# A change to a kernel

A Trainium2 kernel in raw Bass. Each change is traced through the code before it is run; then its result is given, and at the end why.

## The inputs

From the reference program:

~~~python
kernel_name = 'mk_seq_preln_d2_jaxref_r8_7814f9'
~~~

The reference program's inputs, by name, type and shape:

~~~text
L0_attn_x: float32 [8, 512, 128]
L0_attn_w: float32 [384, 128]
L0_attn_w_out: float32 [128, 128]
L0_ffn_router_w: float32 [8, 128]
L0_ffn_w1: float32 [8, 128, 512]
L0_ffn_b1: float32 [8, 512]
L0_ffn_w2: float32 [8, 512, 128]
L0_ffn_b2: float32 [8, 128]
L1_attn_w_attn: float32 [128, 144]
L1_attn_w_proj: float32 [128, 128]
L1_ffn_w_freq_real: float32 [128, 128]
L1_ffn_w_freq_imag: float32 [128, 128]
L1_ffn_bias: float32 [128]
~~~

## The kernel

This version passes the check below. Parts that the changes do not touch are left out, as marked.

~~~python
from contextlib import ExitStack
import concourse.bass as bass
from concourse import mybir
F32 = mybir.dt.float32
BF16 = mybir.dt.bfloat16
U32 = mybir.dt.uint32
I32 = mybir.dt.int32
ALU = mybir.AluOpType
ACT = mybir.ActivationFunctionType
AX = mybir.AxisListType
P = 128
HEADS = 16
EPS = 1e-5
NEG = -1.0e30
LEAST = -3.0e38
PARTS = 3
class Signal:
    START = 1
    def __init__(self, sem, per, step=1):
        self.sem, self.per, self.step = sem, per, step
    def at(self, turn, nth):
        return turn * (self.per * self.step) + (nth * self.step + self.START)
    def total(self, raised):
        return raised + self.START
def build(nc, x_in, w_qkv, w_out, router_w, w1, b1, w2, b2, w_attn, w_proj, wf_re, wf_im, f_bias,
          consts, out, layout):
    B, T, D = x_in.shape
    E, _, H = w1.shape
    NT = T // P
    L = D // HEADS
    CAP = max(1, int(T * 2.0 / E) + 1)
    HC = H // P
    SCALE = float(L) ** -0.5
    BE = B * E
    GC = 344
    assert CAP == P + 1 and D == P and E * CAP == 3 * GC and BE == 64
    QR = PARTS * PARTS * L
    NQ = HEADS // 4
    with ExitStack() as ctx:
        def sb(name, shape, dt=F32):
            return ctx.enter_context(nc.sbuf_tensor(name, shape, dt))
        made = []
        def signal(name, per=1, step=1):
            made.append(Signal(ctx.enter_context(nc.semaphore(name)), per, step))
            return made[-1]
        def psum(name, banks):
            return ctx.enter_context(nc.psum_tensor(name, [P, 512 * banks], F32))
        bank = {i: psum(f"bank{i}", 1) for i in (0, 1, 2, 7)}
        wide, wide2 = psum("wide", 2), psum("wide2", 2)
        bank[5], bank[6] = wide2[:, 0:512], wide2[:, 512:1024]
        x_sb = sb("x_sb", [P, B, NT, D])
# ... lines 52 to 55 left out
        ident, tri, ones = const("ident"), const("tri"), const("ones")
# ... lines 57 to 75 left out
        wa_sb = sb("wa_sb", [P, D + 2 * L])
        wp_sb = sb("wp_sb", [P, D])
        wf_sb = sb("wf_sb", [P, 2, D])
        fb_sb = sb("fb_sb", [P, D])
        a12 = sb("a12", [P, 2, D])
# ... lines 81 to 87 stand in the diff
        sd = sb("sd", [P, B, NT])
        rstd = sb("rstd", [P, B, NT])
        shift1 = sb("shift1", [P, B, NT])
        xln = sb("xln", [P, NT, D])
        xT = sb("xT", [P, T])
        passed = signal("waits_passed")
        def waits_end(engine):
            engine.sem_inc(passed.sem, 1)
# ... lines 96 to 99 left out
        def scratch(name, shape, dt=F32):
            return stage[0].enter_context(nc.sbuf_tensor(name, shape, dt))
# ... lines 102 to 110 left out
        s_zero = signal("unused_rows_zeroed")
        s_shift = signal("ln1_shift")
# ... lines 113 to 195 left out
        class LayerNorm:
# ... lines 197 to 218 left out
            def dve_var_eps(self, dve, turns):
                dve.wait_ge(self.mv.sem, self.mv.total(turns))
                nc.vector.tensor_scalar(sd[:, :, :], mv[:, :, :, 1], EPS, None, ALU.add).then_inc(self.ve.sem, 1)
            def dve_inverse(self, dve):
                dve.wait_ge(self.sd.sem, self.sd.total(self.nth))
                nc.vector.reciprocal(rstd[:, :, :], sd[:, :, :]).then_inc(self.rstd.sem, 1)
                dve.wait_ge(self.rstd.sem, self.rstd.total(self.nth))
            def act_std(self, act):
# ... lines 227 to 236 stand in the diff
        a_qkv, a_qv, a_kx, a_kxe = A("qkv_psum", NT), A("qv", NT), A("exp_k", NT), A("exp_k_eps")
        a_qmax, a_qc, a_qe, a_qsum = A("q_max"), A("q_shifted"), A("q_exp"), A("q_sum")
        a_kn, a_den, a_rden, a_qs = A("k_norm_psum"), A("denominator"), A("denominator_inverse"), A("q_soft")
# ... lines 240 to 254 left out
        kv = scratch("kv", [P, 2, HEADS * L * L])
# ... lines 256 to 313 left out
        def dve_lin_turn(dve, b, par, tail=True, front=True):
# ... lines 315 to 358 left out
        def act_lin_kx_qv(act, b, par, k, first=False):
# ... lines 360 to 380 left out
        def act_lin_turn(act, b, par, tail=True, front=True, ahead=True):
# ... lines 382 to 429 left out
        def pool_lin_outer(pool, b, par, k, first=False):
# ... lines 431 to 442 left out
        def pool_lin_turn(pool, b, par, front=True):
# ... lines 444 to 464 left out
        def pe_lin_xT(pe, b, first=False):
# ... lines 466 to 479 left out
        def pe_lin_key_sums(pe, b, par, first=False):
# ... lines 481 to 523 left out
        def pe_lin_project(pe, b, last=False):
# ... lines 525 to 536 left out
        def pe_lin_turn(pe, b, par, tail=True, front=True):
# ... lines 538 to 590 left out
        first = scratch("first", [P, BE])
# ... lines 592 to 723 left out
        BY_PE = (5, 6, 7)
        BY_DMA = tuple(b for b in range(B) if b not in BY_PE)
        count = lambda name: ctx.enter_context(nc.semaphore("moe_" + name))
# ... lines 727 to 745 left out
        place = scratch("place", [P, len(BY_PE), T])
# ... lines 747 to 885 left out
        def moe_act(act):
            for q in range(PHASES):
                e, half = divmod(q, 2)
                for c in range(HC):
# ... lines 890 to 892 left out
                    nc.scalar.activation(hT[:, half, c, :], psH[(HC * q + c) % 3], ACT.Gelu,
                                         bias=b1T[:, e * HC + c:e * HC + c + 1]).then_inc(m_h, 1)
# ... lines 895 to 979 left out
        def moe_pe(pe):
# ... lines 981 to 994 left out
                    pe_moe_output(pe, p, i)
            for b in BY_PE:
# ... lines 997 to 1011 stand in the diff
        q_sp, q_p, q_pc = Q("scores_psum", NX), Q("exp", NX), Q("exp_causal", NX)
        q_av, q_o = Q("values_summed", NQ * NT), Q("o", NQ)
# ... lines 1014 to 1027 stand in the diff
        mT = scratch("mT", [PARTS * HEADS, T], BF16)
        pexp = scratch("pexp", [P, 4, 2, T])
        oT = scratch("oT", [P, NQ, T])
        rd = scratch("rd", [P, 2, HEADS])
        y2 = scratch("y2", [P, NT, D])
        y2T = scratch("y2T", [P, T])
        mask_qk = scratch("mask_qk", [P, T])
# ... lines 1035 to 1074 stand in the diff
                if n:
                    dve.wait_ge(sig.sem, sig.at(b, n))
                if n % 2 == 0:
# ... lines 1078 to 1110 stand in the diff
                if n == 0:
                    dve.wait_ge(q_mpart.sem, q_mpart.at(b, 0))
                dve.wait_ge(q_smp.sem, q_smp.at(b, n + 1))
                if n >= 4:
                    dve.wait_ge(q_mx.sem, q_mx.at(b, n - 3))
                elif b:
                    dve.wait_ge(q_mx.sem, q_mx.at(b - 1, NM - 3 + n))
# ... lines 1118 to 1126 stand in the diff
            dve.wait_ge(q_neg.sem, q_neg.at(b, 1))
            dve.wait_ge(q_mTp.sem, q_mTp.at(b, 0))
            split(dve, q_mpart, b, mx[:, :, :], mx[:, :, :], [mp[:, :, n, :] for n in range(PARTS)])
# ... lines 1130 to 1146 stand in the diff
                                    ALU.add).then_inc(q_x.sem, 1)
# ... lines 1148 to 1266 stand in the diff
                act.wait_ge(q_sp.sem, q_sp.at(b, n + 1))
                act.wait_ge(q_av.sem, q_av.at(b, step - 1 if step >= 2 else 0))
                nc.scalar.activation(pexp[:, n % 4, :, 0:w],
                                     psE[n % 2][:, :].rearrange("p (h t) -> p h t", h=2)[:, :, 0:w],
                                     ACT.Exp, scale=SCALE).then_inc(q_p.sem, 1)
        def act_quad(act, b, qd):
            act.wait_ge(q_av.sem, q_av.at(b, (qd + 1) * NT))
            act.wait_ge(q_oTp.sem, q_oTp.at(b, 0))
            nc.scalar.activation(oT[:, qd, :], psO[:, :], ACT.Copy).then_inc(q_o.sem, 1)
        def act_yT(act, b):
# ... lines 1277 to 1287 stand in the diff
                    act_quad(act, b, s // NT - 1)
# ... lines 1289 to 1414 stand in the diff
                for hh in range(2):
                    h = 4 * qd + 2 * half + hh
                    at = psE[half][:, hh * 512:hh * 512 + w]
# ... lines 1418 to 1424 stand in the diff
            if j == 0:
# ... lines 1426 to 1445 stand in the diff
                ins = nc.tensor.transpose(psM2[0][:, k * P:(k + 1) * P], y2[:, k, :], ident)
            ins.then_inc(q_yTp.sem, 1)
        def pe_project(pe, b):
            pe.wait_ge(q_yT.sem, q_yT.at(b, 1))
            for k in range(NT):
# ... lines 1451 to 1516 stand in the diff
        f_xln, f_xTp, f_xT, f_yp, f_b, f_x, f_out = (F("xln", NT), F("xT_psum"), F("xT"), F("y_psum"), F("biased"),
                                                     F("x_updated"), F("stored", 1, 16))
# ... lines 1519 to 1522 left out
        def dve_filter_xln(dve, b, par):
            for k in range(NT):
                nc.vector.tensor_scalar(fx[:, par, k, :], x_sb[:, b, k, :], mv[:, b, k, 0:1],
                                        rstd[:, b, k:k + 1], ALU.subtract, ALU.mult).then_inc(f_xln.sem, 1)
# ... lines 1527 to 1586 left out
        def _(sp):
# ... lines 1588 to 1594 left out
        def _(act):
# ... lines 1596 to 1611 left out
        def _(pe):
# ... lines 1613 to 1616 left out
            moe_pe(pe)
            mqa_pe(pe)
# ... lines 1619 to 1625 stand in the diff
                if i % 2 == 0:
                    dve.wait_ge(s_x[i // 2].sem, s_x[i // 2].total(16 * B // 2))
# ... lines 1628 to 1631 left out
            nc.vector.scalar_tensor_tensor(out=shift1[:, :, :], in0=mv[:, :, :, 0], scalar=-1.0, in1=rstd[:, :, :],
                                           op0=ALU.mult, op1=ALU.mult).then_inc(s_shift.sem, 1)
# ... lines 1634 to 1643 left out
        def _(pool):
# ... lines 1645 to 1670 left out
    layout, at = {}, 0
# ... lines 1672 to 1679 left out
def kernel(**inputs):
# ... lines 1681 to 1689 left out
    for name, a in arrays.items():
        args.append(nc.dram_tensor(name, a.shape, mybir.dt.from_np(a.dtype), kind="ExternalInput").ap())
# ... lines 1692 to 1695 left out
~~~

## The check

Each version is built for the chip and then run in the instruction-level simulator with its race detector on. The run must end, and the outputs must be finite and agree with the reference within bounds. A version can fail by a data race, a semaphore race, a deadlock, NaN or inf, wrong values, a read of memory that it has not written, or a refusal by the build. The simulator fills memory that was never written with NaN and refuses most reads of bytes that still belong to an earlier tile.

## Change 1, to the kernel above

~~~diff
--- before.py
+++ after.py
@@ -81,7 +81,7 @@
         m_sb = sb("m_sb", [P, D])
         ident_bf = sb("ident_bf", [P, P], BF16)
         rest_l = sb("rest_l", [BE, T])
-        kTm = sb("kTm", [P, T], BF16)
+        kTm = sb("kTm", [P, 2, T], BF16)
         qT = sb("qT", [P, 2, HEADS, T], BF16)
         st6 = sb("st6", [P, 2, NT, 6])
         mv = sb("mv", [P, B, NT, 2])
@@ -227,10 +227,6 @@
                 act_preset(act, ACT.Sqrt)
                 act.wait_ge(self.ve.sem, self.ve.total(self.nth))
                 nc.scalar.activation(sd[:, :, :], sd[:, :, :], ACT.Sqrt).then_inc(self.sd.sem, 1)
-        def normalise(s_xln, i):
-            for k in range(NT):
-                nc.vector.tensor_scalar(xln[:, k, :], x_sb[:, i, k, :], mv[:, i, k, 0:1],
-                                                   rstd[:, i, k:k + 1], ALU.subtract, ALU.mult).then_inc(s_xln.sem, 1)
         ln1, ln2, ln3, ln4 = (LayerNorm(f"ln{n}", n) for n in range(1, 5))
         A = lambda name, per=1: signal("lin_" + name, per)
         a_xln, a_xTp, a_xT = A("xln", NT), A("xT_psum"), A("xT")
@@ -997,15 +993,18 @@
                 pe_moe_scatter(pe, E - 1, b)
         Q = lambda name, per=1, step=1: signal("mqa_" + name, per, step)
         q_init = Q("buffers_set")
-        q_xln, q_xTp, q_xT, q_qkvp, q_qkv = Q("xln", NT), Q("xT_psum"), Q("xT"), Q("qkv_psum", 2), Q("qkv", 2)
-        q_kpart, q_qpart, q_v, q_kx, q_qx = Q("k_parts", 5), Q("q_parts", 5), Q("v"), Q("k_slots", PARTS), Q("q_slots", NT * (PARTS - 1))
+        q_xln, q_xTp, q_xT, q_qp = Q("xln", NT), Q("xT_psum"), Q("xT"), Q("q_psum")
+        q_kvp, q_kv, q_kpart, q_qpart = Q("kv_psum"), Q("kv"), Q("k_parts", 5), Q("q_parts", 5)
+        q_v, q_kx = Q("v"), Q("k_slots", PARTS)
         q_kTp, q_kTm, q_kTe = Q("kT_psum"), Q("kT_for_max"), Q("kT_for_exp")
-        q_qx0 = Q("q_slots_first_part", NT)
-        NU = HEADS // 2
-        q_qTp, q_qT = Q("qT_psum", 2 * NT), Q("qT", 2 * NT)
-        max_units = [(k, h, n) for k in range(NT) for n in (max(1, 4 // (k + 1) if k != 2 else 1),)
-                     for h in range(0, HEADS, n)]
+        q_row = [Q(f"q_rows_of_quad_{qd}", PARTS * PARTS, 16) for qd in range(NQ)]
+        max_units = []
+        for h0 in range(0, HEADS, 4):
+            for k in range(NT):
+                nh = max(1, 4 // (k + 1) if k != 2 else 1)
+                max_units += [(k, h, nh) for h in range(h0, h0 + 4, nh)]
         NM = len(max_units)
+        PER_QUAD = NM // NQ
         q_smp, q_mx, q_neg, q_mpart = Q("max_scores_psum", NM), Q("max", NM), Q("neg_max"), Q("neg_max_parts", 5)
         q_mTp, q_mT, q_mrow = Q("neg_max_T_psum"), Q("neg_max_T"), Q("shift_rows", PARTS, 16)
         NX = NQ * NT * 2
@@ -1014,14 +1013,14 @@
         q_oTp, q_rd, q_y = Q("o_back_psum", NT), Q("sum_inverse", NT), Q("y", NT)
         q_yTp, q_yT, q_prp, q_x = Q("yT_psum"), Q("yT"), Q("projected_psum"), Q("x_updated")
         new_stage()
-        qkv = scratch("qkv", [P, NT, D + 2 * L])
+        wq2 = scratch("wq2", [P, D])
+        kv2 = scratch("kv2", [P, NT, 2 * L])
         kp = scratch("kp", [P, PARTS, NT, L], BF16)
         k_rest = scratch("k_rest", [P, NT, L])
-        qp = scratch("qp", [P, PARTS, NT, D], BF16)
-        q_rest = scratch("q_rest", [P, NT, D])
+        qp = scratch("qp", [P, PARTS, T], BF16)
+        q_rest = scratch("q_rest", [P, T])
         vx = scratch("vx", [P, 2, NT, 32])
         kx3 = scratch("kx3", [P, NT, PARTS, PARTS, L], BF16)
-        qx3 = scratch("qx3", [P, NT, HEADS, PARTS, PARTS, L], BF16)
         kTe = scratch("kTe", [P, 2, T], BF16)
         mx = scratch("mx", [P, NT, HEADS])
         mp = scratch("mp", [P, NT, PARTS, HEADS], BF16)
@@ -1035,40 +1034,32 @@
         masked = scratch("masked", [P, 4, T])
         causal_qk, shift_rows = const("causal_qk"), const("shift_rows")
         psM4 = (bank[1], bank[2], bank[7], wide[:, 0:512])
-        psM2, psE, psO = (bank[1], bank[2]), (wide, wide2), bank[7]
+        psA, psM2, psE, psO = bank[0], (bank[1], bank[2]), (wide, wide2), bank[7]
         STEPS = NQ * NT
-        XLN_STEP, XT_STEP, QKV_STEPS, SPLIT_STEP, SLOT_STEP = 1, 5, (6, 7), 8, 11
-        SPLIT_IN_STEP = 4
-        MAX_STEPS = range(2, 14)
-        max_in, at_unit = {}, 0
-        for s in MAX_STEPS:
-            count = -(-(NM - at_unit) // (MAX_STEPS[-1] + 1 - s))
-            max_in[s] = range(at_unit, at_unit + count)
-            at_unit += count
-        assert at_unit == NM and count <= 4
-        NM_EARLY = sum(k < 2 for k, _, _ in max_units)
-        YT_STEP, PROJECT_STEP = 0, 1
-        SHIFT_T_STEP = STEPS - 1
-        rotation, place_in_turn, last_in = [bank[1], bank[2]], [], {}
-        for n in range(NM):
-            if n == max_in[QKV_STEPS[-1] + 2][0]:
-                rotation.append(bank[0])
-            at = rotation.pop(0)
-            rotation.append(at)
-            place_in_turn.append((at, last_in.get(id(at), -1)))
-            last_in[id(at)] = n
-        place_at_start = [(psM4[n % len(psM4)], n - len(psM4)) for n in range(NM)]
-        def max_unit(s, n):
-            return max_in.get(s, ())[n:n + 1]
-        def qT_unit(s, half):
-            return (s + 2,) if half == 0 and s + 2 < 2 * NT else ()
+        XLN_STEPS, XT_STEP, Q_STEP, KV_STEP, K_SPLIT_STEP, SLOT_STEP, KT_STEP = (0, 1), 3, 4, 6, 7, 8, 9
+        Q_SPLIT_STEPS = (5, 6)
+        YT_STEP, PROJECT_STEP, RESIDUAL_STEP = 1, 2, 3
+        KTE_STEP, V_STEP = 1, 1
+        SHIFT_STEP, SHIFT_T_STEP = 13, 14
+        PLACES = "ABCD"
+        max_in = {}
+        at_unit = 0
+        for s, count in enumerate((2, 2, 3, 1, 5, 4, 3, 1, 5, 4, 3, 1, 6, 4, 0, 0)):
+            for i, spot in enumerate(PLACES):
+                n = count // 4 + (("BDAC".index(spot)) < count % 4)
+                max_in[s, spot] = range(at_unit, at_unit + n)
+                at_unit += n
+        assert at_unit == NM
+        place_in_turn, last_in = [], {}
+        for (s, spot), units in max_in.items():
+            for n in units:
+                banks = (0,) if s < 2 else (0, 1) if s == 2 else (1, 2) if s <= KT_STEP else (1, 2, 0)
+                i = min(banks, key=lambda i: last_in.get(i, -1))
+                place_in_turn.append((i, last_in.get(i, -1), i == 0 and s > KT_STEP))
+                last_in[i] = n
+        LAST_BEFORE_XT = max(n for n, (i, _, late) in enumerate(place_in_turn) if i == 0 and not late)
         def fill_k_slots(ops, n):
             return ops(kx3[:, :, :, n, :], kp[:, n].unsqueeze(2).broadcast_to([P, NT, PARTS, L]))
-        def fill_q_slots(ops, k, n):
-            return ops(qx3[:, k, :, n, :, :], qp[:, n, k].rearrange("p (h l) -> p h l", l=L).unsqueeze(2)
-                       .broadcast_to([P, HEADS, PARTS, L]))
-        def act_copy(out, in_):
-            return nc.scalar.activation(out, in_, ACT.Copy)
         def split(dve, sig, b, whole, rest, parts, ops=range(2 * PARTS - 1)):
             for n in ops:
                 part = parts[n // 2]
@@ -1078,33 +1069,28 @@
                     nc.vector.tensor_copy(part, whole if n == 0 else rest).then_inc(sig.sem, 1)
                 else:
                     nc.vector.tensor_tensor(rest, whole if n == 1 else rest, part, ALU.subtract).then_inc(sig.sem, 1)
-        def dve_xln(dve, b):
-            dve.wait_ge(q_xTp.sem, q_xTp.at(b, 0))
-            normalise(q_xln, b)
         def dve_k_parts(dve, b, ops=range(5)):
-            dve.wait_ge(q_qkv.sem, q_qkv.at(b, 2))
+            dve.wait_ge(q_kv.sem, q_kv.at(b, 1))
             dve.wait_ge(q_kx.sem, q_kx.at(b, 0))
-            split(dve, q_kpart, b, qkv[:, :, D:D + L], k_rest[:, :, :], [kp[:, n] for n in range(PARTS)], ops)
+            split(dve, q_kpart, b, kv2[:, :, 0:L], k_rest[:, :, :], [kp[:, n] for n in range(PARTS)], ops)
         def dve_k_slots(dve, b):
             dve.wait_ge(q_kpart.sem, q_kpart.at(b, 5))
             dve.wait_ge(q_kTp.sem, q_kTp.at(b, 0))
             for n in range(PARTS):
                 fill_k_slots(nc.vector.tensor_copy, n).then_inc(q_kx.sem, 1)
-        def dve_q_parts(dve, b, ops=range(5)):
-            dve.wait_ge(q_qkv.sem, q_qkv.at(b, 2))
-            dve.wait_ge(q_qx.sem, q_qx.at(b, 0))
-            split(dve, q_qpart, b, qkv[:, :, 0:D], q_rest[:, :, :], [qp[:, n] for n in range(PARTS)], ops)
-        def dve_v(dve, b, par, first):
-            dve.wait_ge(q_qkv.sem, q_qkv.at(b, 2))
-            if not first:
+        def dve_q_parts(dve, b, ops=range(1, 5)):
+            split(dve, q_qpart, b, psA[:, :], q_rest[:, :], [qp[:, n] for n in range(PARTS)], ops)
+        def dve_v(dve, b, par):
+            dve.wait_ge(q_kv.sem, q_kv.at(b, 1))
+            if b:
                 dve.wait_ge(q_av.sem, q_av.at(b - 1, 0))
-            nc.vector.tensor_copy(vx[:, par, :, 0:L], qkv[:, :, D + L:D + 2 * L]).then_inc(q_v.sem, 1)
-        def dve_keys(dve, b, par):
-            dve.wait_ge(q_kTp.sem, q_kTp.at(b, 1))
-            src = bank[0][:, :].bitcast(BF16)[0:QR, 0:T]
-            nc.vector.tensor_copy(kTm[0:QR, :], src).then_inc(q_kTm.sem, 1)
-            nc.vector.tensor_copy(kTe[0:QR, par, :], src).then_inc(q_kTe.sem, 1)
-        def dve_max(dve, b, units, places):
+            nc.vector.tensor_copy(vx[:, par, :, 0:L], kv2[:, :, L:2 * L]).then_inc(q_v.sem, 1)
+        def dve_kTe(dve, b, par):
+            dve.wait_ge(q_kTm.sem, q_kTm.at(b, 1))
+            if b:
+                dve.wait_ge(q_sp.sem, q_sp.at(b - 1, 0))
+            nc.vector.tensor_copy(kTe[0:QR, par, :], kTm[0:QR, par, :]).then_inc(q_kTe.sem, 1)
+        def dve_max(dve, b, units, bank_of):
             for n in units:
                 k, h, nh = max_units[n]
                 w = P * (k + 1)
@@ -1118,9 +1104,11 @@
                 for hh in range(nh):
                     at = slice(hh * w, hh * w + w)
                     ins = nc.vector.tensor_tensor_reduce(
-                        out=masked[:, n % 4, at], in0=places[n][0][:, at], in1=mask_qk[:, T - w:T], scale=1.0, scalar=LEAST,
+                        out=masked[:, n % 4, at], in0=bank_of(n)[:, at], in1=mask_qk[:, T - w:T], scale=1.0, scalar=LEAST,
                         op0=ALU.add, op1=ALU.max, accum_out=mx[:, k, h + hh:h + hh + 1])
                 ins.then_inc(q_mx.sem, 1)
+        bank_in_turn = lambda n: bank[place_in_turn[n][0]]
+        bank_at_start = lambda n: psM4[n % len(psM4)]
         def dve_shift(dve, b):
             dve.wait_ge(q_mx.sem, q_mx.at(b, NM))
             nc.vector.tensor_scalar(mx[:, :, :], mx[:, :, :], -1.0, None, ALU.mult).then_inc(q_neg.sem, 1)
@@ -1130,17 +1118,16 @@
         def dve_shift_T(dve, b):
             dve.wait_ge(q_mTp.sem, q_mTp.at(b, 1))
             dve.wait_ge(q_mrow.sem, q_mrow.at(b, 0))
-            nc.vector.tensor_copy(mT[:, :], bank[0][:, :].bitcast(BF16)[0:PARTS * HEADS, 0:T]).then_inc(q_mT.sem, 1)
-        def dve_divide(dve, b, tiles):
-            for k in tiles:
-                dve.wait_ge(q_oTp.sem, q_oTp.at(b, k + 1))
-                ps = psM2[k % 2][:, :].rearrange("p (h c) -> p h c", c=32)
-                nc.vector.reciprocal(rd[:, k % 2, :], ps[:, :, L]).then_inc(q_rd.sem, 1)
-                dve.wait_ge(q_rd.sem, q_rd.at(b, k + 1))
-                dve.wait_ge(q_yTp.sem, q_yTp.at(b, 0))
-                nc.vector.tensor_tensor(y2[:, k, :].rearrange("p (h l) -> p h l", l=L), ps[:, :, 0:L],
-                                        rd[:, k % 2, :].unsqueeze(2).broadcast_to([P, HEADS, L]),
-                                        ALU.mult).then_inc(q_y.sem, 1)
+            nc.vector.tensor_copy(mT[:, :], psA[:, :].bitcast(BF16)[0:PARTS * HEADS, 0:T]).then_inc(q_mT.sem, 1)
+        def dve_divide(dve, b, k):
+            dve.wait_ge(q_oTp.sem, q_oTp.at(b, k + 1))
+            ps = psM2[k % 2][:, :].rearrange("p (h c) -> p h c", c=32)
+            nc.vector.reciprocal(rd[:, k % 2, :], ps[:, :, L]).then_inc(q_rd.sem, 1)
+            dve.wait_ge(q_rd.sem, q_rd.at(b, k + 1))
+            dve.wait_ge(q_yTp.sem, q_yTp.at(b, 0))
+            nc.vector.tensor_tensor(y2[:, k, :].rearrange("p (h l) -> p h l", l=L), ps[:, :, 0:L],
+                                    rd[:, k % 2, :].unsqueeze(2).broadcast_to([P, HEADS, L]),
+                                    ALU.mult).then_inc(q_y.sem, 1)
         def dve_residual(dve, b):
             dve.wait_ge(q_prp.sem, q_prp.at(b, 1))
             nc.vector.tensor_tensor(x_sb[:, b], x_sb[:, b], psM2[1][:, :].rearrange("p (k d) -> p k d", d=D),
@@ -1148,119 +1135,101 @@
         def dve_stats(dve, b):
             dve.wait_ge(q_x.sem, q_x.at(b, 1))
             ln4.dve_sequences(dve, b)
-        def dve_turn(dve, b, par, tail=True, middle=True, front=True, stats=True):
-            if middle:
-                dve_v(dve, b + 1, 1 - par, False)
-                dve_keys(dve, b + 1, 1 - par)
+        def dve_turn(dve, b, tail=True, middle=True, front=True):
+            par = b % 2
             if tail:
-                dve_divide(dve, b - 1, (0, 1))
-                dve_divide(dve, b - 1, (2, 3))
-            if stats:
-                dve_stats(dve, b - 2)
+                for k in range(3):
+                    dve_divide(dve, b - 1, k)
             for s in range(STEPS):
-                if tail and s == PROJECT_STEP:
-                    dve_residual(dve, b - 1)
-                if front and s == XLN_STEP:
-                    dve_xln(dve, b + 2)
-                for n in range(4):
+                for place in PLACES:
                     if middle:
-                        dve_max(dve, b + 1, max_unit(s, n), place_in_turn)
-                    at = SPLIT_IN_STEP * (s - SPLIT_STEP) + n
-                    if front and 0 <= at < 5:
-                        dve_k_parts(dve, b + 2, (at,))
-                    if front and 5 <= at < 10:
-                        dve_q_parts(dve, b + 2, (at - 5,))
+                        dve_max(dve, b + 1, max_in[s, place], bank_in_turn)
+                    if tail and s == 0 and place == "B":
+                        dve_divide(dve, b - 1, 3)
+                    if middle and s == KTE_STEP and place == "B":
+                        dve_kTe(dve, b + 1, 1 - par)
+                        dve_v(dve, b + 1, 1 - par)
+                    if tail and s == RESIDUAL_STEP and place == "A":
+                        dve_residual(dve, b - 1)
+                    if tail and s == RESIDUAL_STEP and place == "D":
+                        dve_stats(dve, b - 1)
+                    if front and s in Q_SPLIT_STEPS and place in "AC":
+                        dve_q_parts(dve, b + 2, (2 * Q_SPLIT_STEPS.index(s) + "AC".index(place) + 1,))
+                    if front and s == K_SPLIT_STEP:
+                        dve_k_parts(dve, b + 2, {"A": (0,), "B": (1,), "C": (2, 3), "D": (4,)}[place])
                 if front and s == SLOT_STEP:
                     dve_k_slots(dve, b + 2)
-                if middle and s == MAX_STEPS[-1]:
+                if middle and s == SHIFT_STEP:
                     dve_shift(dve, b + 1)
                 if middle and s == SHIFT_T_STEP:
                     dve_shift_T(dve, b + 1)
         def mqa_dve(dve):
-            dve_xln(dve, 0)
+            nc.vector.scalar_tensor_tensor(out=shift1[:, :, :], in0=mv[:, :, :, 0], scalar=-1.0, in1=rstd[:, :, :],
+                                           op0=ALU.mult, op1=ALU.mult).then_inc(s_shift.sem, 1)
+            nc.vector.tensor_copy(wq2[:, :].rearrange("p (q l h) -> p q l h", l=L, h=4),
+                                  wa_sb[:, 0:D].rearrange("p (q h l) -> p q l h", h=4, l=L)).then_inc(q_init.sem, 1)
             nc.vector.memset(mask_qk[:, 0:T - P], 0.0)
             nc.vector.tensor_copy(mask_qk[:, T - P:T], causal_qk).then_inc(q_init.sem, 1)
-            dve.wait_ge(q_init.sem, q_init.total(1))
             nc.vector.memset(vx[:, :, :, :], 0.0)
             nc.vector.tensor_copy(kTe[64:P, :, :], shift_rows[64:P, :].unsqueeze(2).broadcast_to([64, 2, T])).then_inc(q_init.sem, 1)
-            dve.wait_ge(q_init.sem, q_init.total(2))
+            dve.wait_ge(q_init.sem, q_init.total(3))
             nc.vector.memset(vx[:, :, :, L:L + 1], 1.0).then_inc(q_init.sem, 1)
-            dve.wait_ge(q_init.sem, q_init.total(3))
+            dve.wait_ge(q_init.sem, q_init.total(4))
+            dve_q_parts(dve, 0)
             dve_k_parts(dve, 0)
             dve_k_slots(dve, 0)
-            dve_q_parts(dve, 0)
-            dve_v(dve, 0, 0, True)
-            dve_xln(dve, 1)
-            dve_keys(dve, 0, 0)
-            dve_max(dve, 0, range(NM_EARLY), place_at_start)
+            dve_v(dve, 0, 0)
+            dve_kTe(dve, 0, 0)
+            dve_max(dve, 0, range(2 * PER_QUAD), bank_at_start)
+            dve_q_parts(dve, 1)
             dve_k_parts(dve, 1)
             dve_k_slots(dve, 1)
-            dve_q_parts(dve, 1)
-            dve_max(dve, 0, range(NM_EARLY, NM), place_at_start)
+            dve_max(dve, 0, range(2 * PER_QUAD, NM), bank_at_start)
             dve_shift(dve, 0)
             dve_shift_T(dve, 0)
-            dve_turn(dve, 0, 0, tail=False, stats=False)
-            dve_turn(dve, 1, 1, stats=False)
-            for i in range(1, B // 2 - 1):
-                dve_turn(dve, 2 * i, 0)
-                dve_turn(dve, 2 * i + 1, 1)
-            dve_turn(dve, B - 2, 0, front=False)
-            dve_turn(dve, B - 1, 1, middle=False, front=False)
-            dve_stats(dve, B - 2)
-            dve_divide(dve, B - 1, range(NT))
+            for b in range(B):
+                dve_turn(dve, b, tail=b > 0, middle=b + 1 < B, front=b + 2 < B)
+            for k in range(NT):
+                dve_divide(dve, B - 1, k)
             dve_residual(dve, B - 1)
             dve_stats(dve, B - 1)
             dve.wait_ge(q_x.sem, q_x.total(B))
-        NSLOT = NT * (PARTS - 1)
-        slots_ahead = STEPS - SLOT_STEP
-        def pool_slots(pool, b, m):
-            k, n = divmod(m, PARTS - 1)
-            pool.wait_ge(q_qpart.sem, q_qpart.at(b, 5))
-            pool.wait_ge(q_qTp.sem, q_qTp.at(b, 0))
-            waits_end(pool)
-            fill_q_slots(nc.gpsimd.tensor_copy, k, n + 1).then_inc(q_qx.sem, 1)
         def pool_causal(pool, b, n):
             pool.wait_ge(q_p.sem, q_p.at(b, n + 1))
             waits_end(pool)
             nc.gpsimd.affine_select(out=pexp[:, n % 4, :, 0:P], in_=pexp[:, n % 4, :, 0:P],
                                     pattern=[[0, 2], [1, P]], compare_op=ALU.is_ge, fill=0.0, base=0,
                                     channel_multiplier=-1).then_inc(q_pc.sem, 1)
-        def pool_turn(pool, b, middle=True, front=True):
-            for s in range(STEPS):
-                pool_causal(pool, b, 2 * s)
-                pool_causal(pool, b, 2 * s + 1)
-                if middle and slots_ahead + s < NSLOT:
-                    pool_slots(pool, b + 1, slots_ahead + s)
-                if front and s >= SLOT_STEP:
-                    pool_slots(pool, b + 2, s - SLOT_STEP)
         def mqa_pool(pool):
-            for m in range(slots_ahead):
-                pool_slots(pool, 1, m)
-            pool_turn(pool, 0)
-            pool_turn(pool, 1)
-            with nc.gpsimd.Fori(1, B // 2 - 1) as i:
-                pool_turn(pool, 2 * i)
-                pool_turn(pool, 2 * i + 1)
-            pool_turn(pool, B - 2, front=False)
-            pool_turn(pool, B - 1, middle=False, front=False)
+            with nc.gpsimd.Fori(0, B) as b:
+                for n in range(NX):
+                    pool_causal(pool, b, n)
+        def act_xln(act, b, tiles=range(NT)):
+            act.wait_ge(q_xTp.sem, q_xTp.at(b, 0))
+            for k in tiles:
+                nc.scalar.activation(xln[:, k, :], x_sb[:, b, k, :], ACT.Identity, bias=shift1[:, b, k:k + 1],
+                                     scale=rstd[:, b, k:k + 1]).then_inc(q_xln.sem, 1)
         def act_xT(act, b):
             act.wait_ge(q_xTp.sem, q_xTp.at(b, 1))
-            act.wait_ge(q_qkvp.sem, q_qkvp.at(b, 0))
-            nc.scalar.activation(xT[:, :], bank[0][:, :], ACT.Copy).then_inc(q_xT.sem, 1)
-        def act_qkv(act, b, r):
-            act.wait_ge(q_qkvp.sem, q_qkvp.at(b, r + 1))
+            act.wait_ge(q_kvp.sem, q_kvp.at(b, 0))
+            nc.scalar.activation(xT[:, :], psA[:, :], ACT.Copy).then_inc(q_xT.sem, 1)
+        def act_q_first_part(act, b):
+            act.wait_ge(q_qp.sem, q_qp.at(b, 1))
             act.wait_ge(q_qpart.sem, q_qpart.at(b, 0))
+            for qd in range(NQ):
+                act.wait_ge(q_row[qd].sem, q_row[qd].at(b, 0))
+            nc.scalar.activation(qp[:, 0, :], psA[:, :], ACT.Copy).then_inc(q_qpart.sem, 1)
+        def act_kv(act, b):
+            act.wait_ge(q_kvp.sem, q_kvp.at(b, 1))
             act.wait_ge(q_kpart.sem, q_kpart.at(b, 0))
             act.wait_ge(q_v.sem, q_v.at(b, 0))
-            nc.scalar.activation(qkv[:, 2 * r:2 * r + 2, :],
-                                 bank[0][:, 0:2 * (D + 2 * L)].rearrange("p (k n) -> p k n", k=2),
-                                 ACT.Copy).then_inc(q_qkv.sem, 1)
-        def act_qT(act, b, par, u):
-            k, half = divmod(u, 2)
-            act.wait_ge(q_qTp.sem, q_qTp.at(b, u + 1))
-            nc.scalar.activation(qT[0:QR, par, half * NU:(half + 1) * NU, k * P:(k + 1) * P],
-                                 bank[0][:, :].bitcast(BF16)[0:QR, :].rearrange("p (h t) -> p h t", h=NU),
-                                 ACT.Copy).then_inc(q_qT.sem, 1)
+            nc.scalar.activation(kv2[:, :, :], psA[:, 0:NT * 2 * L].rearrange("p (k n) -> p k n", k=NT),
+                                 ACT.Copy).then_inc(q_kv.sem, 1)
+        def act_kT(act, b, par):
+            act.wait_ge(q_kTp.sem, q_kTp.at(b, 1))
+            act.wait_ge(q_smp.sem, q_smp.at(b - 1, 0))
+            act.wait_ge(q_kTe.sem, q_kTe.at(b - 1, 0))
+            nc.scalar.activation(kTm[0:QR, par, :], psA[:, :].bitcast(BF16)[0:QR, 0:T], ACT.Copy).then_inc(q_kTm.sem, 1)
         def act_exp(act, b, step, halves=(0, 1)):
             w = T - P * (step % NT)
             for n in (2 * step + half for half in halves):
@@ -1277,11 +1246,8 @@
             act.wait_ge(q_yTp.sem, q_yTp.at(b, 1))
             act.wait_ge(q_prp.sem, q_prp.at(b, 0))
             nc.scalar.activation(y2T[:, :], psM2[0][:, :], ACT.Copy).then_inc(q_yT.sem, 1)
-        def act_turn(act, b, par, tail=True, middle=True, front=True):
-            if middle:
-                act.wait_ge(q_sp.sem, q_sp.at(b, 0))
-                act_qT(act, b + 1, 1 - par, 0)
-                act_qT(act, b + 1, 1 - par, 1)
+        def act_turn(act, b, tail=True, front=True):
+            par = b % 2
             act_exp(act, b, 0)
             for s in range(STEPS):
                 if s and s % NT == 0:
@@ -1289,126 +1255,135 @@
                 for half in range(2):
                     if s + 1 < STEPS:
                         act_exp(act, b, s + 1, (half,))
-                    if middle:
-                        for u in qT_unit(s, half):
-                            act_qT(act, b + 1, 1 - par, u)
                 if tail and s == YT_STEP:
                     act_yT(act, b - 1)
+                if front and s in XLN_STEPS:
+                    i = XLN_STEPS.index(s)
+                    act_xln(act, b + 2, (2 * i, 2 * i + 1))
                 if front and s == XT_STEP:
                     act_xT(act, b + 2)
-                if front and s in QKV_STEPS:
-                    act_qkv(act, b + 2, QKV_STEPS.index(s))
-                if front and SLOT_STEP <= s < SLOT_STEP + NT:
-                    act_first_part(act, b + 2, s - SLOT_STEP)
+                if front and s == Q_STEP:
+                    act_q_first_part(act, b + 2)
+                if front and s == KV_STEP:
+                    act_kv(act, b + 2)
+                if front and s == KT_STEP:
+                    act_kT(act, b + 2, par)
             act_quad(act, b, NQ - 1)
-        def act_first_part(act, b, k):
-            act.wait_ge(q_qpart.sem, q_qpart.at(b, 5))
-            act.wait_ge(q_qTp.sem, q_qTp.at(b, 0))
-            fill_q_slots(act_copy, k, 0).then_inc(q_qx0.sem, 1)
         def mqa_act(act):
+            act.wait_ge(s_shift.sem, s_shift.total(3))
+            act_xln(act, 0)
             act_xT(act, 0)
-            for r in range(2):
-                act_qkv(act, 0, r)
-            for k in range(NT):
-                act_first_part(act, 0, k)
-                for n in range(1, PARTS):
-                    fill_q_slots(act_copy, k, n).then_inc(q_qx.sem, 1)
-            act_xT(act, 1)
-            for r in range(2):
-                act_qkv(act, 1, r)
+            act_q_first_part(act, 0)
+            act_xln(act, 1)
+            act_kv(act, 0)
             act.wait_ge(s_zero.sem, s_zero.total(2))
-            for u in range(2 * NT):
-                act_qT(act, 0, 0, u)
-            for k in range(NT):
-                act_first_part(act, 1, k)
-            act_turn(act, 0, 0, tail=False)
-            act_turn(act, 1, 1)
-            with nc.scalar.Fori(1, B // 2 - 1) as i:
-                act_turn(act, 2 * i, 0)
-                act_turn(act, 2 * i + 1, 1)
-            act_turn(act, B - 2, 0, front=False)
-            act_turn(act, B - 1, 1, middle=False, front=False)
+            for b in range(2):
+                if b:
+                    act_kv(act, 1)
+                act.wait_ge(q_kTp.sem, q_kTp.at(b, 1))
+                nc.scalar.activation(kTm[0:QR, b, :], psA[:, :].bitcast(BF16)[0:QR, 0:T], ACT.Copy).then_inc(q_kTm.sem, 1)
+                if b == 0:
+                    act_xT(act, 1)
+                    act_q_first_part(act, 1)
+            for b in range(B):
+                act_turn(act, b, tail=b > 0, front=b + 2 < B)
             act_yT(act, B - 1)
-        def sp_rows(sp, b, par):
+        def sp_q_rows(sp, b, quads):
+            for qd in quads:
+                if b >= 2:
+                    sp.wait_ge(q_sp.sem, q_sp.at(b - 2, 2 * NT * (qd + 1)))
+                for n in range(PARTS):
+                    sp.wait_ge(q_qpart.sem, q_qpart.at(b, 2 * n + 1))
+                    for j in range(PARTS):
+                        row = (n * PARTS + j) * L
+                        sp.dma_start(qT[row:row + L, b % 2, 4 * qd:4 * qd + 4, :],
+                                     qp[32 * qd:32 * qd + 32, n, :]).then_inc(q_row[qd].sem, 16)
+        def sp_shift_rows(sp, b):
             sp.wait_ge(q_mT.sem, q_mT.at(b, 1))
             for n in range(PARTS):
-                sp.dma_start(qT[QR + n:QR + n + 1, par, :, :],
+                sp.dma_start(qT[QR + n:QR + n + 1, b % 2, :, :],
                              mT[n * HEADS:(n + 1) * HEADS, :]).then_inc(q_mrow.sem, 16)
         def mqa_sync(sp):
-            with nc.sync.Fori(0, B // 2) as i:
-                sp_rows(sp, 2 * i, 0)
-                sp_rows(sp, 2 * i + 1, 1)
+            sp.wait_ge(s_zero.sem, s_zero.total(2))
+            for b in range(2):
+                sp_q_rows(sp, b, range(NQ))
+            sp_shift_rows(sp, 0)
+            for b in range(B - 1):
+                if b:
+                    sp_q_rows(sp, b + 1, (NQ - 1,))
+                if b + 2 < B:
+                    sp_q_rows(sp, b + 2, range(NQ - 1))
+                sp_shift_rows(sp, b + 1)
         def pe_xT(pe, b, first=False):
             pe.wait_ge(q_xln.sem, q_xln.at(b, NT))
-            if first:
-                pe.wait_ge(q_qkv.sem, q_qkv.at(b, 0))
-            else:
-                pe.wait_ge(q_qT.sem, q_qT.at(b, 0))
-            for k in range(NT):
-                ins = nc.tensor.transpose(bank[0][:, k * P:(k + 1) * P], xln[:, k, :], ident)
+            if not first:
+                pe.wait_ge(q_mx.sem, q_mx.at(b - 1, LAST_BEFORE_XT + 1))
+            elif b:
+                pe.wait_ge(q_kTm.sem, q_kTm.at(b, 0))
+            for k in range(NT):
+                ins = nc.tensor.transpose(psA[:, k * P:(k + 1) * P], xln[:, k, :], ident)
             ins.then_inc(q_xTp.sem, 1)
-        def pe_qkv(pe, b, r):
+        def pe_q(pe, b):
             pe.wait_ge(q_xT.sem, q_xT.at(b, 1))
-            if r:
-                pe.wait_ge(q_qkv.sem, q_qkv.at(b, r))
-            n = D + 2 * L
-            for j in range(2):
-                k = 2 * r + j
-                ins = nc.tensor.matmul(bank[0][:, j * n:(j + 1) * n], xT[:, k * P:(k + 1) * P], wa_sb[:, :],
+            pe.wait_ge(q_init.sem, q_init.total(1))
+            nc.tensor.matmul(psA[:, :], wq2[:, :], xT[:, :], start=True, stop=True).then_inc(q_qp.sem, 1)
+        def pe_kv(pe, b):
+            pe.wait_ge(q_qpart.sem, q_qpart.at(b, 2))
+            n = 2 * L
+            for k in range(NT):
+                ins = nc.tensor.matmul(psA[:, k * n:(k + 1) * n], xT[:, k * P:(k + 1) * P], wa_sb[:, D:D + n],
                                        start=True, stop=True)
-            ins.then_inc(q_qkvp.sem, 1)
-        def pe_kT(pe, b, first=False):
-            pe.wait_ge(q_kx.sem, q_kx.at(b, 3))
-            pe.wait_ge(q_qkv.sem, q_qkv.at(b + 1 if first else b, 2))
-            pe.wait_ge(q_mT.sem, q_mT.at(b, 0))
-            for k in range(NT):
-                ins = nc.tensor.transpose(bank[0][:, :].bitcast(BF16)[0:QR, k * P:(k + 1) * P],
+            ins.then_inc(q_kvp.sem, 1)
+        def pe_kT(pe, b):
+            pe.wait_ge(q_kx.sem, q_kx.at(b, PARTS))
+            pe.wait_ge(q_kv.sem, q_kv.at(b, 1))
+            for k in range(NT):
+                ins = nc.tensor.transpose(psA[:, :].bitcast(BF16)[0:QR, k * P:(k + 1) * P],
                                           kx3[:, k].rearrange("p n j l -> p (n j l)"), ident_bf[:, :])
             ins.then_inc(q_kTp.sem, 1)
-        def pe_qT(pe, b, u):
-            k, half = divmod(u, 2)
-            pe.wait_ge(q_qx.sem, q_qx.at(b, (PARTS - 1) * (k + 1)))
-            pe.wait_ge(q_qx0.sem, q_qx0.at(b, k + 1))
-            if u == 0:
-                pe.wait_ge(q_kTe.sem, q_kTe.at(b, 1))
-            else:
-                pe.wait_ge(q_qT.sem, q_qT.at(b, u))
-            for h in range(NU):
-                ins = nc.tensor.transpose(bank[0][:, :].bitcast(BF16)[0:QR, h * P:(h + 1) * P],
-                                          qx3[:, k, half * NU + h].rearrange("p n j l -> p (n j l)"), ident_bf[:, :])
-            ins.then_inc(q_qTp.sem, 1)
-        def pe_max(pe, b, par, units, places, first=False, front=True):
+        def pe_max_unit(pe, b, n, place):
+            k, h, nh = max_units[n]
+            pe.wait_ge(q_row[h // 4].sem, q_row[h // 4].at(b, PARTS * PARTS))
+            pe.wait_ge(q_kTm.sem, q_kTm.at(b, 1))
+            w = P * (k + 1)
+            for hh in range(nh):
+                ins = nc.tensor.matmul(place[:, hh * w:(hh + 1) * w], qT[:, b % 2, h + hh, k * P:(k + 1) * P],
+                                       kTm[:, b % 2, 0:w], start=True, stop=True)
+            ins.then_inc(q_smp.sem, 1)
+        def pe_max(pe, b, units, front):
             for n in units:
-                k, h, nh = max_units[n]
-                pe.wait_ge(q_qT.sem, q_qT.at(b, 2 * k + 2))
-                place, before = places[n]
+                i, before, late = place_in_turn[n]
                 if before >= 0:
                     pe.wait_ge(q_mx.sem, q_mx.at(b, before + 1))
-                elif place is bank[0] and front:
-                    pe.wait_ge(q_qkv.sem, q_qkv.at(b + 1, 2))
-                elif place is bank[0]:
-                    pe.wait_ge(q_qT.sem, q_qT.at(b, 2 * NT))
-                elif not first:
+                elif i == 0:
+                    pe.wait_ge(q_mT.sem, q_mT.at(b, 0))
+                elif i == 1:
+                    pe.wait_ge(q_yT.sem, q_yT.at(b - 1, 0))
+                else:
                     pe.wait_ge(q_x.sem, q_x.at(b - 1, 0))
-                w = P * (k + 1)
-                for hh in range(nh):
-                    at = place[:, hh * w:(hh + 1) * w]
-                    ins = nc.tensor.matmul(at, qT[:, par, h + hh, k * P:(k + 1) * P], kTm[:, 0:w], start=True, stop=True)
-                ins.then_inc(q_smp.sem, 1)
+                if late and front:
+                    pe.wait_ge(q_kTm.sem, q_kTm.at(b + 1, 1))
+                pe_max_unit(pe, b, n, bank[i])
+        def pe_max_at_start(pe, units):
+            for n in units:
+                if n >= len(psM4):
+                    pe.wait_ge(q_mx.sem, q_mx.at(0, n - len(psM4) + 1))
+                pe_max_unit(pe, 0, n, psM4[n % len(psM4)])
         def pe_shift(pe, b, front):
             pe.wait_ge(q_mpart.sem, q_mpart.at(b, 5))
             if front:
-                pe.wait_ge(q_qkv.sem, q_qkv.at(b + 1, 2))
-            waits_end(pe)
-            for k in range(NT):
-                ins = nc.tensor.transpose(bank[0][:, :].bitcast(BF16)[0:PARTS * HEADS, k * P:(k + 1) * P],
+                pe.wait_ge(q_kTm.sem, q_kTm.at(b + 1, 1))
+            for k in range(NT):
+                ins = nc.tensor.transpose(psA[:, :].bitcast(BF16)[0:PARTS * HEADS, k * P:(k + 1) * P],
                                           mp[:, k].rearrange("p n h -> p (n h)"), ident_bf[:, :])
             ins.then_inc(q_mTp.sem, 1)
-        def pe_scores(pe, b, par, step, halves=(0, 1)):
+        def pe_scores(pe, b, step, halves=(0, 1)):
             qd, j = divmod(step, NT)
             w = T - P * j
+            par = b % 2
             if step == 0:
                 pe.wait_ge(q_mrow.sem, q_mrow.at(b, PARTS))
+                pe.wait_ge(q_kTe.sem, q_kTe.at(b, 1))
             for half in halves:
                 n = 2 * step + half
                 pe.wait_ge(q_p.sem, q_p.at(b, n - 1 if n >= 2 else 0))
@@ -1418,7 +1393,7 @@
                     ins = nc.tensor.matmul(at, kTe[:, par, j * P:(j + 1) * P], qT[:, par, h, j * P:T],
                                            start=True, stop=True)
                 ins.then_inc(q_sp.sem, 1)
-        def pe_values(pe, b, par, step):
+        def pe_values(pe, b, step):
             qd, j = divmod(step, NT)
             w = T - P * j
             pe.wait_ge(q_pc.sem, q_pc.at(b, 2 * step + 2))
@@ -1426,20 +1401,19 @@
                 pe.wait_ge(q_v.sem, q_v.at(b, 1))
                 pe.wait_ge(q_o.sem, q_o.at(b, qd))
             for g in range(4):
-                ins = nc.tensor.matmul(psO[32 * g:32 * g + 32, j * P:T], vx[:, par, j, :],
+                ins = nc.tensor.matmul(psO[32 * g:32 * g + 32, j * P:T], vx[:, b % 2, j, :],
                                        pexp[:, (2 * step + g // 2) % 4, g % 2, 0:w], start=j == 0, stop=j == NT - 1)
             ins.then_inc(q_av.sem, 1)
-        def pe_back(pe, b, tiles, last):
-            for k in tiles:
-                pe.wait_ge(q_o.sem, q_o.at(b, NQ))
-                if k >= 2:
-                    pe.wait_ge(q_y.sem, q_y.at(b, k - 1))
-                else:
-                    pe.wait_ge(q_mx.sem, q_mx.at(b + (1 if last else 2), 0))
-                    pe.wait_ge(q_x.sem, q_x.at(b, 0))
-                for qd in range(NQ):
-                    ins = nc.tensor.transpose(psM2[k % 2][:, qd * P:(qd + 1) * P], oT[:, qd, k * P:(k + 1) * P], ident)
-                ins.then_inc(q_oTp.sem, 1)
+        def pe_back(pe, b, k, last=False):
+            pe.wait_ge(q_o.sem, q_o.at(b, NQ))
+            if k >= 2:
+                pe.wait_ge(q_y.sem, q_y.at(b, k - 1))
+            else:
+                pe.wait_ge(q_mx.sem, q_mx.at(b + (1 if last else 2), 0))
+                pe.wait_ge(q_x.sem, q_x.at(b, 0))
+            for qd in range(NQ):
+                ins = nc.tensor.transpose(psM2[k % 2][:, qd * P:(qd + 1) * P], oT[:, qd, k * P:(k + 1) * P], ident)
+            ins.then_inc(q_oTp.sem, 1)
         def pe_yT(pe, b):
             pe.wait_ge(q_y.sem, q_y.at(b, NT))
             for k in range(NT):
@@ -1451,66 +1425,57 @@
                 ins = nc.tensor.matmul(psM2[1][:, k * D:(k + 1) * D], y2T[:, k * P:(k + 1) * P], wp_sb[:, :],
                                        start=True, stop=True)
             ins.then_inc(q_prp.sem, 1)
-        def pe_turn(pe, b, par, tail=True, middle=True, front=True):
-            if middle:
-                pe_kT(pe, b + 1)
-                pe_qT(pe, b + 1, 0)
+        def pe_turn(pe, b, tail=True, middle=True, front=True):
             if tail:
-                pe_back(pe, b - 1, (0, 1), False)
-            if middle:
-                pe_qT(pe, b + 1, 1)
+                pe_back(pe, b - 1, 0)
+            pe_scores(pe, b, 0)
             if tail:
-                pe_back(pe, b - 1, (2, 3), False)
-            pe_scores(pe, b, par, 0)
+                pe_back(pe, b - 1, 1)
             for s in range(STEPS):
-                for half in range(2):
+                for half, place in ((0, "A"), (1, "B")):
                     if s + 1 < STEPS:
-                        pe_scores(pe, b, par, s + 1, (half,))
+                        pe_scores(pe, b, s + 1, (half,))
+                    if tail and s == 0:
+                        pe_back(pe, b - 1, 2 + half)
                     if middle:
-                        for u in qT_unit(s, half):
-                            pe_qT(pe, b + 1, u)
-                    if middle:
-                        pe_max(pe, b + 1, 1 - par, max_unit(s, half), place_in_turn, front=front)
+                        pe_max(pe, b + 1, max_in[s, place], front)
                 if tail and s == YT_STEP:
                     pe_yT(pe, b - 1)
                 if tail and s == PROJECT_STEP:
                     pe_project(pe, b - 1)
                 if front and s == XT_STEP:
                     pe_xT(pe, b + 2)
-                if front and s in QKV_STEPS:
-                    pe_qkv(pe, b + 2, QKV_STEPS.index(s))
+                if front and s == Q_STEP:
+                    pe_q(pe, b + 2)
+                if front and s == KV_STEP:
+                    pe_kv(pe, b + 2)
+                if front and s == KT_STEP:
+                    pe_kT(pe, b + 2)
                 if middle:
-                    pe_max(pe, b + 1, 1 - par, max_unit(s, 2), place_in_turn, front=front)
+                    pe_max(pe, b + 1, max_in[s, "C"], front)
+                pe_values(pe, b, s)
+                if middle:
+                    pe_max(pe, b + 1, max_in[s, "D"], front)
                 if middle and s == SHIFT_T_STEP:
                     pe_shift(pe, b + 1, front)
-                pe_values(pe, b, par, s)
-                if middle:
-                    pe_max(pe, b + 1, 1 - par, max_unit(s, 3), place_in_turn, front=front)
         def mqa_pe(pe):
             pe_xT(pe, 0, first=True)
-            for r in range(2):
-                pe_qkv(pe, 0, r)
+            pe_q(pe, 0)
+            pe_kv(pe, 0)
+            pe_kT(pe, 0)
+            pe.wait_ge(q_init.sem, q_init.total(4))
             pe_xT(pe, 1, first=True)
-            for r in range(2):
-                pe_qkv(pe, 1, r)
-            pe.wait_ge(q_init.sem, q_init.total(3))
-            pe_kT(pe, 0, first=True)
-            for u in range(2 * NT):
-                pe_qT(pe, 0, u)
-                if u == 2 * NT - 1:
-                    pe_max(pe, 0, 0, range(NM_EARLY, NM), place_at_start, first=True)
-                elif u % 2 and u > 1:
-                    pe_max(pe, 0, 0, [n for n in range(NM) if max_units[n][0] == u // 2 - 1],
-                           place_at_start, first=True)
+            pe_q(pe, 1)
+            pe_max_at_start(pe, range(2 * PER_QUAD))
+            pe_kv(pe, 1)
+            pe_max_at_start(pe, range(2 * PER_QUAD, 3 * PER_QUAD))
+            pe_kT(pe, 1)
+            pe_max_at_start(pe, range(3 * PER_QUAD, NM))
             pe_shift(pe, 0, True)
-            pe_turn(pe, 0, 0, tail=False)
-            pe_turn(pe, 1, 1)
-            with nc.tensor.Fori(1, B // 2 - 1) as i:
-                pe_turn(pe, 2 * i, 0)
-                pe_turn(pe, 2 * i + 1, 1)
-            pe_turn(pe, B - 2, 0, front=False)
-            pe_turn(pe, B - 1, 1, middle=False, front=False)
-            pe_back(pe, B - 1, range(NT), True)
+            for b in range(B):
+                pe_turn(pe, b, tail=b > 0, middle=b + 1 < B, front=b + 2 < B)
+            for k in range(NT):
+                pe_back(pe, B - 1, k, True)
             pe_yT(pe, B - 1)
             pe_project(pe, B - 1)
         F = lambda name, per=1, step=1: signal("filter_" + name, per, step)
@@ -1619,7 +1584,7 @@
             filter_pe(pe)
         @block.vector
         def _(dve):
-            nc.vector.memset(kTm[64:P, :], 0.0).then_inc(s_zero.sem, 1)
+            nc.vector.memset(kTm[64:P, :, :], 0.0).then_inc(s_zero.sem, 1)
             nc.vector.memset(qT[64:P, :, :, :], 0.0).then_inc(s_zero.sem, 1)
             dve.wait_ge(s_started, LIN)
             for i in range(B // 2):
~~~

### Trace

**Step 1. Inventory, in diff order.**
- `kTm` becomes `[P, 2, T]` BF16, which adds 1024 bytes per partition.
- `normalise` is deleted.
- The signals `q_qp`, `q_kvp`, `q_kv` and four `q_row` (9 DMAs each, step 16) replace the qkv, qx and qT signals. `max_units` is reordered by quad.
- Scratch: `wq2` and `kv2` replace `qkv`; `qp` and `q_rest` become transposed; `qx3` goes.
- The step tables, `max_in` and `place_in_turn` are rewritten, and `LAST_BEFORE_XT` is new.
- DVE: q split from PSUM, `dve_kTe`, turn order, `wq2`, `shift1`.
- Pool keeps only the causal select.
- ACT: xln, first q part, kv and kT. SP: q rows by DMA. PE: `pe_q`, `pe_kv`, max order, turn.
- The `kTm` memset covers both slots.

**Step 2. Shapes and units.** The assertion gives E = 8, so B = 8, T = 512, NT = 4, L = 8, QR = 72. Each quad has 1+2+4+4 = 11 units, so NM = 44. The counts `2,2,3,1,5,4,3,1,5,4,3,1,6,4` sum to 44, and the assertion holds. The widest unit is 512 fp32 columns, one bank. Scratch shrinks by far more than `kTm` grows; the totals of other stages are not printed.

**Step 3. Is the q layout right?** `wq2` orders columns (q l h), so `psA` partition 32·qd+4·l+h holds head 4·qd+h, element l. The DMA takes 32 partitions in order (l, h) into `qT[row:row+L, b % 2, 4*qd:4*qd+4, :]`, which is also (l, h, t). Row (n·3+j)·8 carries q part n for each j; `kx3[:, :, :, n, :]` places k part n under each first index. All nine products appear, with matching element order.

**Step 4. The q split and its reuse.** ACT writes `qp[:, 0]` (count 1), DVE op 1 subtracts from `psA` (2), op 2 writes part 1 (3), op 4 part 2 (5). SP waits `2 * n + 1`, that is 1, 3, 5, each matching its writer. Could a new part overwrite `qp` under a DMA? ACT waits `q_row[qd].at(b, 0)` for all four quads, the full 144 per earlier sequence, before part 0, and DVE follows ACT. That also keeps two sequences' DMAs off one count, the hazard the Trainium skill's "DMA: Bandwidth & Descriptors" warns of. `psA` has one PSUM tensor input in op 1, which is legal.

**Step 5. `qT` overwrites.** For b >= 2, SP waits `q_sp.at(b - 2, 8*(qd+1))`, all scores of that quad; max reads of b-2 come earlier on PE, whose matmuls complete in order. Rows 72 to 74 are written after `q_mT`, after every max unit of that sequence, and those units needed quad 3 rows, which needed all 32 scores of b-2. Rows 64 up are zeroed before, and SP waits `s_zero.total(2)`.

**Step 6. SP order, a deadlock?** Iteration 0: quads 0 to 2 of sequence 2 (scores 8, 16, 24 of sequence 0), then shift rows of 1. Iteration 1: quad 3 of 2, then quads 0 to 2 of 3. Turn 1 of PE needs quad 3 of sequence 2 at unit 33, at step 11; SP has it early in turn 1. ACT step 4 in turn 1 waits for sequence 2's rows, quad 3 included, also available. The last iteration, 6, does quad 3 and shift rows of 7. No cycle appears.

**Step 7. Bank 0 in a turn.** Units 0 to 3 go to bank 0, 4 to bank 1, 5 to bank 0, 6 to bank 1, 7 to bank 2. `LAST_BEFORE_XT` = 5, and `pe_xT` waits `q_mx.at(b - 1, 6)`, so DVE has read unit 5. Next come xT, read by ACT (`q_xT`); q, read by ACT then DVE (`q_qpart` 2 before `pe_kv`); kv (`q_kv` before `pe_kT`); kT (`q_kTm` before late units and `pe_shift`). Unit 0 of the next turn waits `q_mT.at(b, 0)`. Every same-bank pair of engines is ordered.

**Step 8. Banks 1 and 2.** `pe_back` 0 and 1 wait for all earlier maxes and the earlier residual; 2 and 3 wait `q_y` 1 and 2. Unit 4 waits `q_yT.at(b - 1, 0)`; here b is turn+1, so ACT has read the yT of turn-1. Unit 7 at step 3 place B waits for `q_x`; DVE runs the residual at place A of step 3. PE projects at step 2. This order is acyclic.

**Step 9. DVE against PE at step 0.** PE: back 0, scores 0, back 1, scores 1 half 0, back 2, half 1, back 3, unit 0, values 0, unit 1. DVE: divides 0 to 2, unit 0, divide 3, unit 1. Back 3 needs only `q_y` 2. Unit 1 needs `q_mx` 1, which divide 3 does not block. At steps 5 to 9, op 1 waits for ACT's step 4, PE kv at step 6 for op 1, the k split at 7 for ACT's kv, slots at 8, kT at 9. Each consumer is a later step.

**Step 10. `kTm`, `kTe`, `vx`.** `act_kT` for b+2 waits for maxes through b and `kTe` of b, the last readers of that slot. `dve_kTe` for b+1 waits all scores of b-1. `dve_v` waits all values of b-1, and `act_kv` waits `q_v.at(b, 0)` before refilling `kv2`. Scores wait `q_kTe.at(b, 1)`.

**Step 11. Start-up.** PE: xT0, q0, kv0, kT0, xT1 (after `kTm` of 0), q1, units 0 to 21, kv1, 22 to 32, kT1, 33 to 43. DVE does q1, k1 and slots between units 21 and 22. PE can put units 22 to 25 in free banks and stalls at 26 until DVE resumes; DVE needs only ACT's `act_kv(1)`, whose matmul precedes unit 22. It drains.

**Step 12. Unseen producers.** `s_shift.total(3)` needs three increments: `_(dve)` and `mqa_dve` print one each, and the other would lie in left-out code, plausibly LN2. DVE newly reads `wa_sb`; the load's wait is left out. Callers of `normalise` elsewhere are not visible. The printed lines establish no fault in any of these.

**Step 13. Pool, tails, weighing.** Pool runs 32 selects for each of 8 sequences, matching `q_p`. Statistics cover 0 to 6 in turns 1 to 7, and 7 at the end. No failure is found; a pass is expected. The riskiest access is the DMA into `qT` under scores of b-2, closed by `sp.wait_ge(q_sp.sem, q_sp.at(b - 2, 2 * NT * (qd + 1)))`. The residual doubt is the unseen third `s_shift` increment and the `wa_sb` load.

Verdict before the run: it passes the check (chance of passing: 80 in 100).

### Result

The version passed the check.

## Why change 1 passed

A near version deadlocked:

~~~text
DeadlockException: Deadlock detected!
simulate(): machine quiescent with 5 timeline(s) still parked — deadlock:
  Core 0: ACT waits for PE, PE waits for DVE, DVE waits for ACT.
  The program has branches, so an instruction said to be still to come may never run.
  Core 0: ACT is stuck at I-1197 (EventSemaphore, just before kernel.py:1226): mqa_kT_psum (Sem210) is 2 and must be >= 3. PE I-3978 (Matmult, kernel.py:1341) would add 1, but comes 18 instructions after I-3947, where PE is stuck; 6 more instructions would add to it.
[cut]
~~~

From that version to this one:

~~~diff
--- before.py
+++ after.py
@@ -1279,7 +1279,7 @@
             act.wait_ge(s_zero.sem, s_zero.total(2))
             for b in range(2):
-                act.wait_ge(q_kTp.sem, q_kTp.at(b, 1))
                 if b:
                     act_kv(act, 1)
+                act.wait_ge(q_kTp.sem, q_kTp.at(b, 1))
                 nc.scalar.activation(kTm[0:QR, b, :], psA[:, :].bitcast(BF16)[0:QR, 0:T], ACT.Copy).then_inc(q_kTm.sem, 1)
                 if b == 0:
~~~

The place most easily broken is the start-up loop over ACT, DVE and PE. The rule comes from the code: `act_kv(act, 1)` must be issued before ACT waits for the kT of sequence 1.

`pe_kT(pe, 1)` waits for `q_kv` and for the three `q_kx` slot fills of sequence 1. `act_kv` raises the first; DVE makes the second only after `dve_k_parts(dve, 1)` has passed its own `q_kv` wait. DVE does that work between max units 21 and 22. PE uses four places, so it can issue units 22 to 25, but unit 26 waits for 23 maxes, that is, for the max of unit 22.

In the passing version ACT runs `act_kv(act, 1)` first, so DVE resumes, PE reaches `pe_kT`, and the `q_kTp` wait is met. ACT's `act_kv` needs only `pe_kv(pe, 1)`, which stands before unit 22, and earlier sequence-0 work.

The near version put `act.wait_ge(q_kTp.sem, q_kTp.at(b, 1))` ahead of `act_kv`. For b = 1 that is 1 + 1 + 1 = 3. The message shows exactly this: `mqa_kT_psum` is 2, one kT done, and must be 3. It prints the cycle ACT, PE, DVE, ACT. PE's wait at I-3947 is likely the max wait of unit 26, and DVE's is likely `q_kv`; the cut message names neither.

On a chip. No chip run of this version is shown, and a pass in the simulator leaves that open.

The trace in hindsight. The forecast was right. Step 11 decided it: its stall at unit 26 and `act_kv(1)` as DVE's release are correct, but it never set down that ACT issues `act_kv` before its `q_kTp` wait, the order the near version broke.

Step 9: "Each consumer is a later step" is false; `pe_kv` and `act_kv` both stand at step 6, `pe_kT` and `act_kT` both at step 9. "Back 3 needs only `q_y` 2" is false too: `pe_back` also waits `q_o.at(b, NQ)`, already met by back 0.

Step 12 rested on left-out lines, guessing LN2 for the third `s_shift` increment. The pass settles in the simulator that the count, the `wa_sb` load and `normalise` callers are sound.

To carry over. When a software pipeline's prologue is reordered, check on each engine that the work which feeds a result is issued before that engine's wait for the result, following the chain through every engine and counting how many units the free banks allow.
